# Embedding gathers of the later batch tiles moved into a hardware loop on the GpSimd queue, with tile-store accounting unified on one semaphore pair

A Trainium2 kernel in raw Bass, reviewed for correctness before it was run.

## The reference

~~~python
import numpy as np
import jax
import jax.numpy as jnp
def _softmax(x, axis=-1):
    return jax.nn.softmax(x, axis=axis)
def _gelu(x):
    return jax.nn.gelu(x, approximate=True)
def _silu(x):
    return jax.nn.silu(x)
def _sigmoid(x):
    return jax.nn.sigmoid(x)
def _layernorm(x, axis=-1, eps=1e-05):
    m = jnp.mean(x, axis=axis, keepdims=True)
    v = jnp.var(x, axis=axis, keepdims=True)
    return (x - m) / jnp.sqrt(v + eps)
def _scatter_add(tgt, idx, src, axis=0):
    return tgt.at[idx].add(src)
def _segment_sum(src, seg, n):
    return jax.ops.segment_sum(src, seg, n)
kernel_name = 'mk_dlrm_tower_d1_rec_r8_d8b130'
def setup_inputs(seed: int=0):
    np.random.seed(seed)
    _w = jnp.asarray
    def _rec_inputs():
        import jax
        import jax.numpy as jnp
        _tk = jax.random.key(seed)
        dense_ctx = jax.random.normal(jax.random.fold_in(_tk, 190), (1024, 16), jnp.float32)
        ids = jnp.stack([jax.random.randint(jax.random.fold_in(_tk, 200 + f), (1024,), 0, v, jnp.int32) for f, v in enumerate([125000, 1250, 1000, 1000, 1000, 125000, 12500, 1250, 1250, 1000, 125000, 12500, 125000, 1000, 12500, 1000, 1250, 1000, 125000, 1250, 1000, 1000, 1250, 1250])], axis=1)
        tbl_0 = 0.05 * jax.random.normal(jax.random.fold_in(_tk, 500 + 0), (125000, 16), jnp.float32)
        tbl_1 = 0.05 * jax.random.normal(jax.random.fold_in(_tk, 500 + 1), (1250, 16), jnp.float32)
        tbl_2 = 0.05 * jax.random.normal(jax.random.fold_in(_tk, 500 + 2), (1000, 16), jnp.float32)
        tbl_3 = 0.05 * jax.random.normal(jax.random.fold_in(_tk, 500 + 3), (1000, 16), jnp.float32)
        tbl_4 = 0.05 * jax.random.normal(jax.random.fold_in(_tk, 500 + 4), (1000, 16), jnp.float32)
        tbl_5 = 0.05 * jax.random.normal(jax.random.fold_in(_tk, 500 + 5), (125000, 16), jnp.float32)
        tbl_6 = 0.05 * jax.random.normal(jax.random.fold_in(_tk, 500 + 6), (12500, 16), jnp.float32)
        tbl_7 = 0.05 * jax.random.normal(jax.random.fold_in(_tk, 500 + 7), (1250, 16), jnp.float32)
        tbl_8 = 0.05 * jax.random.normal(jax.random.fold_in(_tk, 500 + 8), (1250, 16), jnp.float32)
        tbl_9 = 0.05 * jax.random.normal(jax.random.fold_in(_tk, 500 + 9), (1000, 16), jnp.float32)
        tbl_10 = 0.05 * jax.random.normal(jax.random.fold_in(_tk, 500 + 10), (125000, 16), jnp.float32)
        tbl_11 = 0.05 * jax.random.normal(jax.random.fold_in(_tk, 500 + 11), (12500, 16), jnp.float32)
        tbl_12 = 0.05 * jax.random.normal(jax.random.fold_in(_tk, 500 + 12), (125000, 16), jnp.float32)
        tbl_13 = 0.05 * jax.random.normal(jax.random.fold_in(_tk, 500 + 13), (1000, 16), jnp.float32)
        tbl_14 = 0.05 * jax.random.normal(jax.random.fold_in(_tk, 500 + 14), (12500, 16), jnp.float32)
        tbl_15 = 0.05 * jax.random.normal(jax.random.fold_in(_tk, 500 + 15), (1000, 16), jnp.float32)
        tbl_16 = 0.05 * jax.random.normal(jax.random.fold_in(_tk, 500 + 16), (1250, 16), jnp.float32)
        tbl_17 = 0.05 * jax.random.normal(jax.random.fold_in(_tk, 500 + 17), (1000, 16), jnp.float32)
        tbl_18 = 0.05 * jax.random.normal(jax.random.fold_in(_tk, 500 + 18), (125000, 16), jnp.float32)
        tbl_19 = 0.05 * jax.random.normal(jax.random.fold_in(_tk, 500 + 19), (1250, 16), jnp.float32)
        tbl_20 = 0.05 * jax.random.normal(jax.random.fold_in(_tk, 500 + 20), (1000, 16), jnp.float32)
        tbl_21 = 0.05 * jax.random.normal(jax.random.fold_in(_tk, 500 + 21), (1000, 16), jnp.float32)
        tbl_22 = 0.05 * jax.random.normal(jax.random.fold_in(_tk, 500 + 22), (1250, 16), jnp.float32)
        tbl_23 = 0.05 * jax.random.normal(jax.random.fold_in(_tk, 500 + 23), (1250, 16), jnp.float32)
        _rk = jax.random.fold_in(_tk, 7)
        W_top1 = 0.0693375 * jax.random.normal(jax.random.fold_in(_tk, 801), (208, 512), jnp.float32)
        W_top2 = 0.0441942 * jax.random.normal(jax.random.fold_in(_tk, 802), (512, 256), jnp.float32)
        W_top3 = 0.0625 * jax.random.normal(jax.random.fold_in(_tk, 803), (256, 1), jnp.float32)
        b_top1 = jnp.zeros((512,), jnp.float32)
        b_top2 = jnp.zeros((256,), jnp.float32)
        return (dense_ctx, ids, tbl_0, tbl_1, tbl_2, tbl_3, tbl_4, tbl_5, tbl_6, tbl_7, tbl_8, tbl_9, tbl_10, tbl_11, tbl_12, tbl_13, tbl_14, tbl_15, tbl_16, tbl_17, tbl_18, tbl_19, tbl_20, tbl_21, tbl_22, tbl_23, W_top1, b_top1, W_top2, b_top2, W_top3)
    dense_ctx, ids, tbl_0, tbl_1, tbl_2, tbl_3, tbl_4, tbl_5, tbl_6, tbl_7, tbl_8, tbl_9, tbl_10, tbl_11, tbl_12, tbl_13, tbl_14, tbl_15, tbl_16, tbl_17, tbl_18, tbl_19, tbl_20, tbl_21, tbl_22, tbl_23, W_top1, b_top1, W_top2, b_top2, W_top3 = _rec_inputs()
    def _L0_rec_setup():
        import jax, jax.numpy as jnp
        import numpy as np
        B, F, D = (512, 24, 16)
        LAYER_SIZES = [64, 64, 64]
        def _cin_forward(X0, Ws):
            F_ = X0.shape[1]
            Xk = X0
            outs = []
            for W in Ws:
                H_prev = Xk.shape[1]
                Wr = W.reshape(F_, H_prev, W.shape[1])
                Xk = jnp.einsum('bfd,bhd,fho->bod', X0, Xk, Wr)
                outs.append(Xk.sum(axis=2))
            return jnp.concatenate(outs, axis=1)
        key = jax.random.key(seed)
        k0, k1, k2, k3 = jax.random.split(key, 4)
        X0 = jax.random.normal(k0, (B, F, D), dtype=jnp.float32)
        prev = F
        Ws = []
        for k, h in zip((k1, k2, k3), LAYER_SIZES):
            Ws.append(jax.random.normal(k, (prev * F, h), dtype=jnp.float32) * 0.01)
            prev = h
        return {'X0': X0, 'W0': Ws[0], 'W1': Ws[1], 'W2': Ws[2]}
    _L0_rec_all = _L0_rec_setup()
    _L0_rec_in = {k: v for k, v in _L0_rec_all.items() if k in ('W0', 'W1', 'W2')}
    del _L0_rec_all
    return {'dense_ctx': dense_ctx, 'ids': ids, 'tbl_0': tbl_0, 'tbl_1': tbl_1, 'tbl_2': tbl_2, 'tbl_3': tbl_3, 'tbl_4': tbl_4, 'tbl_5': tbl_5, 'tbl_6': tbl_6, 'tbl_7': tbl_7, 'tbl_8': tbl_8, 'tbl_9': tbl_9, 'tbl_10': tbl_10, 'tbl_11': tbl_11, 'tbl_12': tbl_12, 'tbl_13': tbl_13, 'tbl_14': tbl_14, 'tbl_15': tbl_15, 'tbl_16': tbl_16, 'tbl_17': tbl_17, 'tbl_18': tbl_18, 'tbl_19': tbl_19, 'tbl_20': tbl_20, 'tbl_21': tbl_21, 'tbl_22': tbl_22, 'tbl_23': tbl_23, 'W_top1': W_top1, 'b_top1': b_top1, 'W_top2': W_top2, 'b_top2': b_top2, 'W_top3': W_top3, 'L0_rec_W0': _L0_rec_in['W0'], 'L0_rec_W1': _L0_rec_in['W1'], 'L0_rec_W2': _L0_rec_in['W2']}
def reference(dense_ctx, ids, tbl_0, tbl_1, tbl_2, tbl_3, tbl_4, tbl_5, tbl_6, tbl_7, tbl_8, tbl_9, tbl_10, tbl_11, tbl_12, tbl_13, tbl_14, tbl_15, tbl_16, tbl_17, tbl_18, tbl_19, tbl_20, tbl_21, tbl_22, tbl_23, W_top1, b_top1, W_top2, b_top2, W_top3, L0_rec_W0, L0_rec_W1, L0_rec_W2):
    import jax
    import jax.numpy as jnp
    def _L0_rec_ref(X0, W0, W1, W2):
        import jax, jax.numpy as jnp
        import numpy as np
        B, F, D = (512, 24, 16)
        LAYER_SIZES = [64, 64, 64]
        def _cin_forward(X0, Ws):
            F_ = X0.shape[1]
            Xk = X0
            outs = []
            for W in Ws:
                H_prev = Xk.shape[1]
                Wr = W.reshape(F_, H_prev, W.shape[1])
                Xk = jnp.einsum('bfd,bhd,fho->bod', X0, Xk, Wr)
                outs.append(Xk.sum(axis=2))
            return jnp.concatenate(outs, axis=1)
        return _cin_forward(X0, (W0, W1, W2))
    e = jnp.stack([tbl_0[ids[:, 0]], tbl_1[ids[:, 1]], tbl_2[ids[:, 2]], tbl_3[ids[:, 3]], tbl_4[ids[:, 4]], tbl_5[ids[:, 5]], tbl_6[ids[:, 6]], tbl_7[ids[:, 7]], tbl_8[ids[:, 8]], tbl_9[ids[:, 9]], tbl_10[ids[:, 10]], tbl_11[ids[:, 11]], tbl_12[ids[:, 12]], tbl_13[ids[:, 13]], tbl_14[ids[:, 14]], tbl_15[ids[:, 15]], tbl_16[ids[:, 16]], tbl_17[ids[:, 17]], tbl_18[ids[:, 18]], tbl_19[ids[:, 19]], tbl_20[ids[:, 20]], tbl_21[ids[:, 21]], tbl_22[ids[:, 22]], tbl_23[ids[:, 23]]], axis=1)
    z = _L0_rec_ref(e, L0_rec_W0, L0_rec_W1, L0_rec_W2)
    z = z.reshape(z.shape[0], -1)
    h = jnp.concatenate([z, dense_ctx], axis=1)
    h = jnp.maximum(h @ W_top1 + b_top1, 0.0)
    h = jnp.maximum(h @ W_top2 + b_top2, 0.0)
    y = h @ W_top3
    return y
_drawn_inputs = setup_inputs
def setup_inputs(seed=0):
    import zlib
    import numpy as np
    out = dict(_drawn_inputs(seed))
    spreads = {'b_top1': (0.0, 0.1), 'b_top2': (0.0, 0.1)}
    factors = {'tbl_0': 8.0,
     'tbl_1': 8.0,
     'tbl_2': 8.0,
     'tbl_3': 8.0,
     'tbl_4': 8.0,
     'tbl_5': 8.0,
     'tbl_6': 8.0,
     'tbl_7': 8.0,
     'tbl_8': 8.0,
     'tbl_9': 8.0,
     'tbl_10': 8.0,
     'tbl_11': 8.0,
     'tbl_12': 8.0,
     'tbl_13': 8.0,
     'tbl_14': 8.0,
     'tbl_15': 8.0,
     'tbl_16': 8.0,
     'tbl_17': 8.0,
     'tbl_18': 8.0,
     'tbl_19': 8.0,
     'tbl_20': 8.0,
     'tbl_21': 8.0,
     'tbl_22': 8.0,
     'tbl_23': 8.0,
     'L0_rec_W0': 8.0,
     'L0_rec_W1': 8.0,
     'L0_rec_W2': 8.0}
    for name, (base, spread) in spreads.items():
        noise = np.random.default_rng([zlib.crc32(name.encode()), seed]).standard_normal(out[name].shape)
        drawn = base * np.exp(spread * noise) if base else spread * noise
        out[name] = jnp.asarray(drawn.astype(out[name].dtype))
    for name, factor in factors.items():
        out[name] = (out[name] * factor).astype(out[name].dtype)
    return out
~~~

## The kernel before

This version passed the check below.

~~~python
from contextlib import ExitStack
import concourse.bass as bass
from concourse import mybir
F32 = mybir.dt.float32
ALU = mybir.AluOpType
ACT = mybir.ActivationFunctionType
AX = mybir.AxisListType
BATCH, F, D, H, DENSE = 1024, 24, 16, 64, 16
M1, M2 = 512, 256
TILE_ROWS = 128
TILES = BATCH // TILE_ROWS
UNITS = 2 * TILES
W = 4
GROUPS = UNITS // W
ROWS_U = TILE_ROWS // 2
COLS = ROWS_U * D
HALF = COLS // 2
RB = 8
KB = HALF // 128
FR, HR = 8, 16
NI, NJ = F // FR, H // HR
NP2 = NI * NJ
J3 = F // 2 + 1
ROWS_Q = KB * RB
GQ = W * ROWS_Q
GROWS = 2 * GQ
QUARTERS = 4
ZR = 5
AS = 3
WARM = (40, 8, 8, 30)
STORES = 16 * 2
PER_SLOT = NI + NP2
def made_x1(u, i):
    return i + 1 if u == 0 else NI + PER_SLOT * (u - 1) + i + 1
def made_x2(u, n):
    return NI + PER_SLOT * u + (NI if u + 1 < UNITS else 0) + n + 1
def uses(u):
    return u // 2 + 1
def cin_tower(nc, dense_t, ids, tables, w0a, w0b, w1, w2, wt1, bt1, wt2, bt2, wt3, ident, mask, pick, out):
    x0_dram = nc.dram_tensor("x0_scratch", [TILES, F + FR, 2 * COLS], F32, kind="Internal").ap()
    ctx = ExitStack()
    with ctx:
        def sb(name, shape, dt=F32):
            return ctx.enter_context(nc.sbuf_tensor(name, shape, dt))
        def bank(name, banks=1):
            return ctx.enter_context(nc.psum_tensor(name, [128, 512 * banks], F32))
        def sem(name):
            return ctx.enter_context(nc.semaphore(name))
        ids_sb = sb("ids_sb", [128, TILES * F], mybir.dt.int32)
        id_sb = sb("id_sb", [128, 128])
        mask_sb = sb("mask_sb", [128, RB])
        pick_sb = sb("pick_sb", [128, NJ, 128])
        w0_sb = sb("w0_sb", [128, NI, H])
        w0m_sb = sb("w0m_sb", [128, NI, H])
        w0s_sb = sb("w0s_sb", [128, NI, H])
        w1_sb = sb("w1_sb", [128, NI, NJ, H])
        w2_sb = sb("w2_sb", [128, F // 2, H])
        wt1a_sb = sb("wt1a_sb", [H + DENSE, M1])
        wt1b_sb = sb("wt1b_sb", [2 * H, M1])
        wt2_sb = sb("wt2_sb", [128, M1 // 128, M2])
        wt3_sb = sb("wt3_sb", [128, M2 // 128])
        bt1_sb = sb("bt1_sb", [128, M1 // 128])
        bt2_sb = sb("bt2_sb", [128, M2 // 128])
        x0_rows = [sb(f"x0_rows{p}", [128, F * D]) for p in range(2)]
        x0_quarters = [sb(f"x0_quarters{e}", [128, COLS // QUARTERS]) for e in range(2)]
        A = [[sb(f"A{a}{i}", [128, COLS]) for i in range(NI)] for a in range(AS)]
        C = [sb(f"C{i}", [128, COLS]) for i in range(NI)]
        Z = [sb(f"Z{r}", [128, COLS]) for r in range(ZR)]
        x1_sb = [sb(f"x1_sb{e}", [128, HALF]) for e in range(2)]
        x2_sb = sb("x2_sb", [128, HALF])
        x2_rows = sb("x2_rows", [128, KB, 128])
        x0_diag = [sb(f"x0_diag{e}", [128, 2 * KB, 2 * J3, RB]) for e in range(2)]
        G = sb("G", [128, J3, GROWS])
        z1_q = sb("z1_q", [128, BATCH // 2])
        dense_y = sb("dense_y", [2 * DENSE + 1, BATCH])
        dense_sb, y_sb = dense_y[0:DENSE, :], dense_y[2 * DENSE:2 * DENSE + 1, :]
        z1_dense = sb("z1_dense", [H + DENSE, GROWS])
        z23 = sb("z23", [128, GROWS])
        h1 = [sb(f"h1_{m}", [128, GROWS]) for m in range(M1 // 128)]
        h2 = [sb(f"h2_{m}", [128, GROWS]) for m in range(M2 // 128)]
        ps_b = [bank(f"ps_b{e}", 2) for e in range(2)]
        ps_x2, ps_x1, ps_tower = bank("ps_x2"), bank("ps_x1"), bank("ps_tower")
        ps_turn = bank("ps_turn")
        ids_in = sem("ids_in")
        gathered_part = [sem(f"gathered_part{i}") for i in range(NI)]
        gathered = [sem(f"gathered{p}") for p in range(2)]
        part_stored = [sem(f"part_stored{i}") for i in range(NI)]
        x0_stored = [sem(f"x0_stored{p}") for p in range(2)]
        ident_in, mask_in, pick_in, w0_in, w1_in, tower_in = (sem(n) for n in (
            "ident_in", "mask_in", "pick_in", "w0_in", "w1_in", "tower_in"))
        A_in = [[sem(f"A_in{a}{i}") for i in range(NI)] for a in range(AS)]
        C_in = [sem(f"C_in{i}") for i in range(NI)]
        quarters_in = [sem(f"quarters_in{e}") for e in range(2)]
        y_stored = sem("y_stored")
        z_used, b_made, x2_turned, x0_turned, g_summed = (sem(n) for n in (
            "z_used", "b_made", "x2_turned", "x0_turned", "g_summed"))
        z3_summed, h1_summed, h2_summed, y_summed = (sem(n) for n in (
            "z3_summed", "h1_summed", "h2_summed", "y_summed"))
        x1_copied, x2_copied, x2r_copied, diag_ready, g_copied = (sem(n) for n in (
            "x1_copied", "x2_copied", "x2r_copied", "diag_ready", "g_copied"))
        z12_ready, z3_ready, h1_ready, h2_ready, y_ready = (sem(n) for n in (
            "z12_ready", "z3_ready", "h1_ready", "h2_ready", "y_ready"))
        z_ready, z1_ready, w0_ready, diag_fixed = (sem(n) for n in ("z_ready", "z1_ready", "w0_ready", "diag_fixed"))
        def after(engine, semaphore, count):
            if count > 0:
                engine.wait_ge(semaphore, count)
        def wait_stored(engine, t):
            if t == 0:
                for i in range(NI):
                    engine.wait_ge(part_stored[i], STORES if i == 0 else 16)
            else:
                engine.wait_ge(x0_stored[t % 2], STORES * ((t + 1) // 2))
        block = ctx.enter_context(nc.Block())
        @block.gpsimd
        def _(pool):
            pool.wait_ge(ids_in, 16)
            def gather(t, f, landed):
                pool.indirect_dma_start(
                    out=x0_rows[t % 2][:, f * D:(f + 1) * D], out_offset=None, in_=tables[f],
                    in_offset=bass.IndirectOffsetOnAxis(ap=ids_sb[:, t * F + f:t * F + f + 1], axis=0),
                ).then_inc(landed, 16)
            for f in range(F):
                gather(0, f, gathered_part[f // FR])
            for t in range(1, TILES):
                if t >= 2:
                    wait_stored(pool, t - 2)
                for f in range(F):
                    gather(t, f, gathered[t % 2])
        @block.sync
        def _(sp):
            sp.dma_start(ids_sb[:, :], ids).then_inc(ids_in, 16)
            sp.dma_start(id_sb[:, :], ident).then_inc(ident_in, 16)
            sp.dma_start(mask_sb[:, :], mask).then_inc(mask_in, 16)
            sp.dma_start(w0_sb[:, :, :], w0a).then_inc(w0_in, 16)
            sp.dma_start(w0m_sb[:, :, :], w0b).then_inc(w0_in, 16)
            sp.dma_start(pick_sb[:, :, :], pick).then_inc(pick_in, 16)
            sp.dma_start(w1_sb[:, :, :, :], w1).then_inc(w1_in, 16)
            def store_rows(t, fs, at, stored):
                n = fs.stop - fs.start
                v = x0_dram[t:t + 1, at:at + n, :].rearrange("t f (b d) -> (t b) f d", d=D)
                src = x0_rows[t % 2][:, D * fs.start:D * fs.stop].rearrange("p (f d) -> p f d", d=D)
                sp.dma_start(v, src).then_inc(stored, 16)
            def rows_of(u, at, n):
                e = u % 2
                return x0_dram[u // 2:u // 2 + 1, at:at + n, COLS * e:COLS * (e + 1)]
            def load_a(u, i):
                sp.dma_start(A[u % AS][i][:, :], rows_of(u, FR * i, FR).to_broadcast([HR, FR, COLS]))\
                    .then_inc(A_in[u % AS][i], 16)
            def load_c(u, i):
                src = rows_of(u, FR * i, HR).rearrange("t f c -> (t f) c").unsqueeze(1)
                sp.dma_start(C[i][:, :], src.to_broadcast([HR, FR, COLS])).then_inc(C_in[i], 16)
            def load_quarters(u):
                src = rows_of(u, 0, F + FR).rearrange("t f (h c) -> (t f) h c", h=QUARTERS)
                sp.dma_start(x0_quarters[u % 2][:, :], src).then_inc(quarters_in[u % 2], 16)
            for i in range(NI):
                sp.wait_ge(gathered_part[i], 16 * FR)
                store_rows(0, slice(FR * i, FR * (i + 1)), FR * i, part_stored[i])
                if i == 0:
                    store_rows(0, slice(0, FR), F, part_stored[0])
                if i == 1:
                    sp.wait_ge(part_stored[0], STORES)
                    load_a(0, 0)
                    sp.wait_ge(part_stored[1], 16)
                    load_c(0, 0)
                    load_a(0, 1)
            sp.wait_ge(part_stored[2], 16)
            load_c(0, 1)
            load_a(0, 2)
            load_c(0, 2)
            for i in range(NI):
                load_a(1, i)
            for i in range(NI):
                sp.wait_ge(z_ready, made_x1(0, i))
                load_c(1, i)
            load_quarters(0)
            load_quarters(1)
            for dst, src in ((w2_sb[:, :, :], w2), (wt1a_sb[:, :], wt1[0]), (wt1b_sb[:, :], wt1[1]),
                             (wt2_sb[:, :, :], wt2), (wt3_sb[:, :], wt3), (bt1_sb[:, :], bt1),
                             (bt2_sb[:, :], bt2), (dense_sb[:, :], dense_t)):
                sp.dma_start(dst, src).then_inc(tower_in, 16)
            for u in range(2, UNITS):
                if u % 2 == 0:
                    sp.wait_ge(gathered[u // 2 % 2], 16 * F * ((u // 2 + 1) // 2))
                    store_rows(u // 2, slice(0, F), 0, x0_stored[u // 2 % 2])
                    store_rows(u // 2, slice(0, FR), F, x0_stored[u // 2 % 2])
                    wait_stored(sp, u // 2)
                for i in range(NI):
                    sp.wait_ge(z_ready, made_x1(u - 1, i))
                    load_c(u, i)
                for i in range(NI):
                    if u >= AS:
                        sp.wait_ge(z_ready, made_x2(u - AS, NP2 - NI + i))
                    load_a(u, i)
                sp.wait_ge(x0_turned, u - 1)
                load_quarters(u)
            sp.wait_ge(y_ready, GROUPS)
            sp.dma_start(out, y_sb[:, :]).then_inc(y_stored, 16)
            sp.wait_ge(y_stored, 16)
        @block.vector
        def _(dve):
            dve.wait_ge(mask_in, 16)
            for e in range(2):
                for k in range(2 * KB):
                    nc.vector.tensor_copy(x0_diag[e][:, k, F, :], mask_sb[:, :])
                last = nc.vector.memset(x0_diag[e][:, :, F + 1, :], 0.0)
            last.then_inc(diag_fixed, 1)
            dve.wait_ge(w0_in, 32)
            nc.vector.tensor_tensor(w0s_sb[:, :, :], w0_sb[:, :, :], w0m_sb[:, :, :], ALU.add)\
                .then_inc(w0_ready, 1)
            def cross1(u, i):
                s = made_x1(u, i) - 1
                dve.wait_ge(A_in[u % AS][i], 16 * (u // AS + 1))
                dve.wait_ge(C_in[i], 16 * (u + 1))
                after(dve, z_used, s - ZR + 1)
                nc.vector.tensor_tensor(Z[s % ZR][:, :], A[u % AS][i][:, :], C[i][:, :], ALU.mult).then_inc(z_ready, 1)
            def cross2(u, n):
                s, j, i = made_x2(u, n) - 1, n // NI, n % NI
                if i == 0:
                    dve.wait_ge(b_made, NJ * u + j + 1)
                after(dve, z_used, s - ZR + 1)
                nc.vector.tensor_tensor(Z[s % ZR][:, :], A[u % AS][i][:, :], ps_b[j % 2][:, :], ALU.mult)\
                    .then_inc(z_ready, 1)
            def sum_x1(u):
                dve.wait_ge(x1_copied, u + 1)
                nc.vector.tensor_reduce(
                    z1_q[:, u * ROWS_Q:(u + 1) * ROWS_Q],
                    x1_sb[u % 2][:, :].rearrange("p (b d) -> p b d", d=D), AX.X, ALU.add)\
                    .then_inc(z1_ready, 1)
            for i in range(NI):
                cross1(0, i)
            sum_x1(0)
            for u in range(UNITS):
                if u + 1 < UNITS:
                    for i in range(NI):
                        cross1(u + 1, i)
                for n in range(NP2):
                    cross2(u, n)
                    if n == 5 and u + 1 < UNITS:
                        sum_x1(u + 1)
        def mm(out, lhsT, rhs, start=True, stop=True):
            return nc.tensor.matmul(out, lhsT, rhs, start=start, stop=stop)
        @block.tensor
        def _(pe):
            def keep_warm(n):
                for _ in range(n):
                    nc.tensor.transpose(ps_tower[:, 0:128], id_sb[:, :], id_sb[:, :])
            def cross1(u, i):
                s = made_x1(u, i) - 1
                if i == 0:
                    after(pe, x1_copied, u)
                pe.wait_ge(z_ready, s + 1)
                for q in range(2):
                    m = mm(ps_x1[H * q:H * (q + 1), :], w0s_sb[:, i, :], Z[s % ZR][:, HALF * q:HALF * (q + 1)],
                           i == 0, i == NI - 1)
                m.then_inc(z_used, 1)
            def make_b(u, j):
                if j == 0:
                    pe.wait_ge(x1_copied, u + 1)
                if j >= 2:
                    pe.wait_ge(z_ready, made_x2(u, NI * (j - 2) + NI - 1))
                elif u > 0:
                    pe.wait_ge(z_ready, made_x2(u - 1, NI * (j + 2) + NI - 1))
                for q in range(2):
                    m = mm(ps_b[j % 2][:, HALF * q:HALF * (q + 1)], pick_sb[H * q:H * (q + 1), j, :],
                           x1_sb[u % 2][H * q:H * (q + 1), :])
                m.then_inc(b_made, 1)
            def cross2(u, n):
                s, j, i = made_x2(u, n) - 1, n // NI, n % NI
                if n == 0:
                    after(pe, x2_copied, u)
                pe.wait_ge(z_ready, s + 1)
                for q in range(2):
                    m = mm(ps_x2[H * q:H * (q + 1), :], w1_sb[:, i, j, :], Z[s % ZR][:, HALF * q:HALF * (q + 1)],
                           n == 0, n == NP2 - 1)
                m.then_inc(z_used, 1)
            def turn_x2(u):
                pe.wait_ge(x2_copied, u + 1)
                pe.wait_ge(diag_ready, u + 1)
                for k in range(KB):
                    last = nc.tensor.transpose(ps_turn[:, 128 * k:128 * (k + 1)],
                                               x2_sb[:, 128 * k:128 * (k + 1)], id_sb[:, :])
                last.then_inc(x2_turned, 1)
            def turn_x0(u):
                pe.wait_ge(quarters_in[u % 2], 16 * uses(u))
                after(pe, g_copied, 2 * u)
                for k in range(2):
                    last = nc.tensor.transpose(ps_turn[:, 128 * k:128 * (k + 1)],
                                               x0_quarters[u % 2][:, 128 * k:128 * (k + 1)], id_sb[:, :])
                last.then_inc(x0_turned, 1)
            def sum_g(u, q):
                if q == 0:
                    pe.wait_ge(x2r_copied, u + 1)
                else:
                    pe.wait_ge(g_copied, 2 * u + 1)
                for k in range(KB):
                    for par in range(2):
                        last = mm(ps_turn[H * par:H * (par + 1), J3 * RB * k:J3 * RB * (k + 1)],
                                  x2_rows[:, k, H * q:H * (q + 1)],
                                  x0_diag[u % 2][:, KB * q + k, par:2 * J3:2, :])
                last.then_inc(g_summed, 1)
            def sum_z3(g, js=range(F // 2)):
                if js[0] == 0:
                    pe.wait_ge(g_copied, 2 * W * (g + 1))
                    after(pe, y_ready, g)
                for j in js:
                    for q in range(2):
                        last = mm(ps_tower[H * (1 - q):H * (2 - q), 0:GQ], w2_sb[:, j, :],
                                  G[:, j, GQ * q:GQ * (q + 1)], j == 0, j == F // 2 - 1)
                if js[-1] == F // 2 - 1:
                    last.then_inc(z3_summed, 1)
            def sum_h1(g, m, banks=(ps_tower,)):
                if m == 0:
                    pe.wait_ge(z12_ready, 4 * (g + 1))
                    pe.wait_ge(z3_ready, 2 * (g + 1))
                if m >= len(banks):
                    pe.wait_ge(h1_ready, M1 // 128 * g + m + 1 - len(banks))
                ps = banks[m % len(banks)][:, 0:GROWS]
                mm(ps, wt1a_sb[:, 128 * m:128 * (m + 1)], z1_dense[:, :], True, False)
                mm(ps, wt1b_sb[:, 128 * m:128 * (m + 1)], z23[:, :], False, True).then_inc(h1_summed, 1)
            def sum_h2(g, m, banks=(ps_tower,)):
                pe.wait_ge(h1_ready, M1 // 128 * (g + 1))
                if m >= len(banks):
                    pe.wait_ge(h2_ready, M2 // 128 * g + m + 1 - len(banks))
                for k in range(M1 // 128):
                    last = mm(banks[m % len(banks)][:, 0:GROWS], wt2_sb[:, k, 128 * m:128 * (m + 1)],
                              h1[k][:, :], k == 0, k == M1 // 128 - 1)
                last.then_inc(h2_summed, 1)
            def sum_y(g):
                pe.wait_ge(h2_ready, M2 // 128 * (g + 1))
                for k in range(M2 // 128):
                    last = mm(ps_tower[0:1, 0:GROWS], wt3_sb[:, k:k + 1], h2[k][:, :], k == 0, k == M2 // 128 - 1)
                last.then_inc(y_summed, 1)
            def tower(g, w, n):
                if w == 0 and n in (8, 9, 10):
                    at = 4 * (n - 8)
                    sum_z3(g, range(at, at + F // 6))
                if w == 1 and n in (1, 5, 8):
                    sum_h1(g, (1, 5, 8).index(n))
                if (w, n) == (2, 1):
                    sum_h1(g, 3)
                if (w, n) == (2, 8):
                    sum_h2(g, 0)
                if (w, n) == (3, 1):
                    sum_h2(g, 1)
                if (w, n) == (3, 8):
                    sum_y(g)
            def slot(u):
                g, w = u // W, u % W
                if u == W:
                    pe.wait_ge(tower_in, 16 * 8)
                make_b(u, 1)
                if u + 1 < UNITS:
                    for i in range(NI):
                        cross1(u + 1, i)
                if u > 0:
                    turn_x2(u - 1)
                for n in range(NP2):
                    cross2(u, n)
                    if n == 2:
                        make_b(u, 2)
                    if u > 0 and n in (2, 4):
                        sum_g(u - 1, n // 2 - 1)
                    if n == 5:
                        make_b(u, 3)
                    if n == 6:
                        turn_x0(u)
                    if n == 9 and u + 1 < UNITS:
                        make_b(u + 1, 0)
                    if g > 0:
                        tower(g - 1, w, n)
            pe.wait_ge(ident_in, 16)
            pe.wait_ge(part_stored[1], 16)
            keep_warm(WARM[0])
            pe.wait_ge(w0_ready, 1)
            for i in range(NI):
                cross1(0, i)
                keep_warm(WARM[1 + i])
            pe.wait_ge(pick_in, 16)
            make_b(0, 0)
            pe.wait_ge(w1_in, 16)
            pe.wait_ge(diag_fixed, 1)
            for u in range(UNITS):
                slot(u)
            turn_x2(UNITS - 1)
            for q in range(2):
                sum_g(UNITS - 1, q)
            sum_z3(GROUPS - 1)
            for m in range(M1 // 128):
                sum_h1(GROUPS - 1, m, (ps_tower, ps_x1))
            for m in range(M2 // 128):
                sum_h2(GROUPS - 1, m, (ps_tower, ps_x1))
            sum_y(GROUPS - 1)
        @block.scalar
        def _(act):
            def copy_x1(u):
                act.wait_ge(z_used, made_x1(u, NI - 1))
                if u >= 2:
                    act.wait_ge(b_made, NJ * (u - 1))
                    act.wait_ge(z1_ready, u - 1)
                nc.scalar.copy(x1_sb[u % 2][:, :], ps_x1[:, :]).then_inc(x1_copied, 1)
            def copy_x2(u):
                act.wait_ge(z_used, made_x2(u, NP2 - 1))
                after(act, x2_turned, u)
                nc.scalar.copy(x2_sb[:, :], ps_x2[:, :]).then_inc(x2_copied, 1)
            def copy_x2_rows(u):
                act.wait_ge(x2_turned, u + 1)
                after(act, g_summed, 2 * u)
                nc.scalar.copy(x2_rows[:, :, :].rearrange("p k n -> p (k n)"), ps_turn[:, :])\
                    .then_inc(x2r_copied, 1)
            def spread_x0(u):
                act.wait_ge(x0_turned, u + 1)
                after(act, g_summed, 2 * (u - 1))
                for b in range(RB):
                    last = nc.scalar.activation(
                        x0_diag[u % 2][:, :, 0:F, b].rearrange("p (h k) f -> p k h f", k=2),
                        ps_turn[:, 0:256].rearrange("p (k f h) -> p k h f", k=2, h=QUARTERS)[:, :, :, 0:F],
                        ACT.Copy, scale=mask_sb[:, b:b + 1])
                last.then_inc(diag_ready, 1)
            def copy_g(u, q):
                g, w = u // W, u % W
                act.wait_ge(g_summed, 2 * u + q + 1)
                if w == 0 and q == 0:
                    after(act, z3_summed, g)
                    after(act, z12_ready, 4 * g)
                at = GQ * q + ROWS_Q * w
                nc.scalar.copy(
                    G[:, :, at:at + ROWS_Q].rearrange("p j (k b) -> p k j b", b=RB),
                    ps_turn[:, 0:KB * J3 * RB].rearrange("p (k j b) -> p k j b", k=KB, j=J3))\
                    .then_inc(g_copied, 1)
            def copy_z12(g):
                act.wait_ge(z1_ready, W * (g + 1))
                act.wait_ge(g_copied, 2 * W * (g + 1))
                after(act, h1_summed, M1 // 128 * g)
                for q in range(2):
                    nc.scalar.copy(z1_dense[0:H, GQ * q:GQ * (q + 1)],
                                   z1_q[H * q:H * (q + 1), GQ * g:GQ * (g + 1)]).then_inc(z12_ready, 1)
                nc.scalar.copy(z1_dense[H:H + DENSE, :], dense_sb[:, GROWS * g:GROWS * (g + 1)])\
                    .then_inc(z12_ready, 1)
                nc.scalar.copy(z23[0:H, :], G[0:H, J3 - 1, :]).then_inc(z12_ready, 1)
            def copy_z3(g):
                act.wait_ge(z3_summed, g + 1)
                for q in range(2):
                    nc.scalar.copy(z23[H:2 * H, GQ * q:GQ * (q + 1)], ps_tower[H * (1 - q):H * (2 - q), 0:GQ])\
                        .then_inc(z3_ready, 1)
            def relu_h1(g, m, banks=(ps_tower,)):
                act.wait_ge(h1_summed, M1 // 128 * g + m + 1)
                if m == 0:
                    after(act, h2_summed, M2 // 128 * g)
                nc.scalar.activation(h1[m][:, :], banks[m % len(banks)][:, 0:GROWS], ACT.Relu, bias=bt1_sb[:, m:m + 1])\
                    .then_inc(h1_ready, 1)
            def relu_h2(g, m, banks=(ps_tower,)):
                act.wait_ge(h2_summed, M2 // 128 * g + m + 1)
                if m == 0:
                    after(act, y_summed, g)
                nc.scalar.activation(h2[m][:, :], banks[m % len(banks)][:, 0:GROWS], ACT.Relu, bias=bt2_sb[:, m:m + 1])\
                    .then_inc(h2_ready, 1)
            def copy_y(g):
                act.wait_ge(y_summed, g + 1)
                nc.scalar.copy(y_sb[:, GROWS * g:GROWS * (g + 1)], ps_tower[0:1, 0:GROWS]).then_inc(y_ready, 1)
            def slot(u):
                g, w = u // W, u % W
                if u == W:
                    act.wait_ge(tower_in, 16 * 8)
                towers = g > 0
                if u > 0:
                    copy_x2(u - 1)
                if u + 1 < UNITS:
                    copy_x1(u + 1)
                if u > 0:
                    copy_x2_rows(u - 1)
                if towers and w == 1:
                    relu_h1(g - 1, 0)
                if towers and w == 2:
                    relu_h1(g - 1, 3)
                if towers and w == 3:
                    relu_h2(g - 1, 1)
                if u > 0:
                    for q in range(2):
                        copy_g(u - 1, q)
                if towers and w == 0:
                    copy_z12(g - 1)
                if towers and w == 1:
                    relu_h1(g - 1, 1)
                spread_x0(u)
                if towers and w == 0:
                    copy_z3(g - 1)
                if towers and w == 1:
                    relu_h1(g - 1, 2)
                if towers and w == 2:
                    relu_h2(g - 1, 0)
                if towers and w == 3:
                    copy_y(g - 1)
            copy_x1(0)
            act.wait_ge(mask_in, 16)
            for u in range(UNITS):
                slot(u)
            copy_x2(UNITS - 1)
            copy_x2_rows(UNITS - 1)
            for q in range(2):
                copy_g(UNITS - 1, q)
            copy_z12(GROUPS - 1)
            copy_z3(GROUPS - 1)
            for m in range(M1 // 128):
                relu_h1(GROUPS - 1, m, (ps_tower, ps_x1))
            for m in range(M2 // 128):
                relu_h2(GROUPS - 1, m, (ps_tower, ps_x1))
            copy_y(GROUPS - 1)
def kernel(**inputs):
    import numpy as np
    import concourse.bacc as bacc
    from concourse import mybir as mb
    from concourse.bass_utils import run_bass_kernel_spmd
    a = {k: np.asarray(v) for k, v in inputs.items()}
    w0 = a["L0_rec_W0"].reshape(F, F, H)
    w0a = np.zeros((HR, FR, NI, H), w0.dtype)
    w0b = np.zeros((HR, FR, NI, H), w0.dtype)
    for i in range(NI):
        for g in range(HR):
            w0a[g, :, i] = w0[FR * i:FR * (i + 1), (FR * i + g) % F]
            if g >= FR:
                w0b[g, :, i] = w0[(FR * i + g) % F, FR * i:FR * (i + 1)]
    w1 = a["L0_rec_W1"].reshape(NI, FR, HR, NJ, H).transpose(2, 1, 0, 3, 4)
    w2 = a["L0_rec_W2"].reshape(F // 2, 128, H).transpose(1, 0, 2)
    wt1 = a["W_top1"]
    pick = np.tile(np.repeat(np.eye(H, dtype=np.float32).reshape(H, HR, NJ).transpose(0, 2, 1), FR, axis=2), (2, 1, 1))
    arrays = {
        "dense_t": a["dense_ctx"].reshape(GROUPS, W, 2, ROWS_Q, DENSE).transpose(4, 0, 2, 1, 3).reshape(DENSE, BATCH),
        "ids": a["ids"].reshape(TILES, 128, F).transpose(1, 0, 2).reshape(128, TILES * F),
        "w0a": w0a.reshape(128, NI, H),
        "w0b": w0b.reshape(128, NI, H),
        "w1": w1.reshape(128, NI, NJ, H),
        "w2": w2,
        "wt1_z1_dense": np.concatenate([wt1[0:H], wt1[3 * H:]], axis=0),
        "wt1_z2_z3": wt1[H:3 * H],
        "bt1": a["b_top1"].reshape(M1 // 128, 128).transpose(1, 0),
        "wt2": a["W_top2"].reshape(M1 // 128, 128, M2).transpose(1, 0, 2),
        "bt2": a["b_top2"].reshape(M2 // 128, 128).transpose(1, 0),
        "wt3": a["W_top3"].reshape(M2 // 128, 128).transpose(1, 0),
        "ident": np.eye(128, dtype=np.float32),
        "mask": np.repeat(np.eye(RB, dtype=np.float32), 128 // RB, axis=0),
        "pick": pick,
    }
    for f in range(F):
        arrays[f"tbl_{f}"] = a[f"tbl_{f}"]
    nc = bacc.Bacc("TRN2", target_bir_lowering=False, num_devices=1)
    arrays = {k: np.ascontiguousarray(v) for k, v in arrays.items()}
    ap = {k: nc.dram_tensor(k, v.shape, mb.dt.from_np(v.dtype), kind="ExternalInput").ap()
          for k, v in arrays.items()}
    out = nc.dram_tensor("y", (1, BATCH), F32, kind="ExternalOutput").ap()
    cin_tower(nc, ap["dense_t"], ap["ids"], [ap[f"tbl_{f}"] for f in range(F)], ap["w0a"], ap["w0b"],
              ap["w1"], ap["w2"], (ap["wt1_z1_dense"], ap["wt1_z2_z3"]), ap["bt1"], ap["wt2"], ap["bt2"],
              ap["wt3"], ap["ident"], ap["mask"], ap["pick"], out)
    y = run_bass_kernel_spmd(nc, [arrays], core_ids=[0]).results[0]["y"]
    return y.reshape(GROUPS, 2, W, ROWS_Q).transpose(0, 2, 1, 3).reshape(BATCH, 1)
~~~

## The change

The gathers of tiles 2 to 7 are rolled into a three-trip GpSimd loop, so that the queue carries one loop body in place of six unrolled copies. Each half of the body copies its tile's 24 index columns from `ids_sb` into a fixed buffer `ids_tile[p]`, so the indirect DMAs keep static offset operands. Tile 0, whose stores are counted on `part_stored`, is credited to `x0_stored[0]` by the sync engine, so that one formula, `STORES * m`, serves every trip.

~~~diff
--- before.py
+++ after.py
@@ -46,8 +46,9 @@
             return ctx.enter_context(nc.psum_tensor(name, [128, 512 * banks], F32))
         def sem(name):
             return ctx.enter_context(nc.semaphore(name))
         ids_sb = sb("ids_sb", [128, TILES * F], mybir.dt.int32)
+        ids_tile = [sb(f"ids_tile{p}", [128, F], mybir.dt.int32) for p in range(2)]
         id_sb = sb("id_sb", [128, 128])
         mask_sb = sb("mask_sb", [128, RB])
         pick_sb = sb("pick_sb", [128, NJ, 128])
         w0_sb = sb("w0_sb", [128, NI, H])
@@ -91,8 +92,9 @@
         A_in = [[sem(f"A_in{a}{i}") for i in range(NI)] for a in range(AS)]
         C_in = [sem(f"C_in{i}") for i in range(NI)]
         quarters_in = [sem(f"quarters_in{e}") for e in range(2)]
         y_stored = sem("y_stored")
+        ids_ready, gathers_begun = sem("ids_ready"), sem("gathers_begun")
         z_used, b_made, x2_turned, x0_turned, g_summed = (sem(n) for n in (
             "z_used", "b_made", "x2_turned", "x0_turned", "g_summed"))
         z3_summed, h1_summed, h2_summed, y_summed = (sem(n) for n in (
             "z3_summed", "h1_summed", "h2_summed", "y_summed"))
@@ -103,30 +105,29 @@
         z_ready, z1_ready, w0_ready, diag_fixed = (sem(n) for n in ("z_ready", "z1_ready", "w0_ready", "diag_fixed"))
         def after(engine, semaphore, count):
             if count > 0:
                 engine.wait_ge(semaphore, count)
-        def wait_stored(engine, t):
-            if t == 0:
-                for i in range(NI):
-                    engine.wait_ge(part_stored[i], STORES if i == 0 else 16)
-            else:
-                engine.wait_ge(x0_stored[t % 2], STORES * ((t + 1) // 2))
         block = ctx.enter_context(nc.Block())
         @block.gpsimd
         def _(pool):
             pool.wait_ge(ids_in, 16)
-            def gather(t, f, landed):
+            def gather(ids_of, p, f, landed):
                 pool.indirect_dma_start(
-                    out=x0_rows[t % 2][:, f * D:(f + 1) * D], out_offset=None, in_=tables[f],
-                    in_offset=bass.IndirectOffsetOnAxis(ap=ids_sb[:, t * F + f:t * F + f + 1], axis=0),
+                    out=x0_rows[p][:, f * D:(f + 1) * D], out_offset=None, in_=tables[f],
+                    in_offset=bass.IndirectOffsetOnAxis(ap=ids_of[:, f:f + 1], axis=0),
                 ).then_inc(landed, 16)
             for f in range(F):
-                gather(0, f, gathered_part[f // FR])
-            for t in range(1, TILES):
-                if t >= 2:
-                    wait_stored(pool, t - 2)
-                for f in range(F):
-                    gather(t, f, gathered[t % 2])
+                gather(ids_sb[:, 0:F], 0, f, gathered_part[f // FR])
+            for f in range(F):
+                gather(ids_sb[:, F:2 * F], 1, f, gathered[1])
+            with pool.Fori(1, TILES // 2) as m:
+                for p in range(2):
+                    pool.wait_ge(x0_stored[p], STORES * m)
+                    pool.tensor_copy(ids_tile[p][:, :], ids_sb[:, bass.ds((2 * m + p) * F, F)]).then_inc(ids_ready, 1)
+                    pool.wait_ge(ids_ready, 2 * m + p - 1)
+                    pool.sem_inc(gathers_begun, 1)
+                    for f in range(F):
+                        gather(ids_tile[p], p, f, gathered[p])
         @block.sync
         def _(sp):
             sp.dma_start(ids_sb[:, :], ids).then_inc(ids_in, 16)
             sp.dma_start(id_sb[:, :], ident).then_inc(ident_in, 16)
@@ -166,8 +167,9 @@
             sp.wait_ge(part_stored[2], 16)
             load_c(0, 1)
             load_a(0, 2)
             load_c(0, 2)
+            sp.sem_inc(x0_stored[0], STORES)
             for i in range(NI):
                 load_a(1, i)
             for i in range(NI):
                 sp.wait_ge(z_ready, made_x1(0, i))
@@ -179,12 +181,13 @@
                              (bt2_sb[:, :], bt2), (dense_sb[:, :], dense_t)):
                 sp.dma_start(dst, src).then_inc(tower_in, 16)
             for u in range(2, UNITS):
                 if u % 2 == 0:
-                    sp.wait_ge(gathered[u // 2 % 2], 16 * F * ((u // 2 + 1) // 2))
-                    store_rows(u // 2, slice(0, F), 0, x0_stored[u // 2 % 2])
-                    store_rows(u // 2, slice(0, FR), F, x0_stored[u // 2 % 2])
-                    wait_stored(sp, u // 2)
+                    t = u // 2
+                    sp.wait_ge(gathered[t % 2], 16 * F * ((t + 1) // 2))
+                    store_rows(t, slice(0, F), 0, x0_stored[t % 2])
+                    store_rows(t, slice(0, FR), F, x0_stored[t % 2])
+                    sp.wait_ge(x0_stored[t % 2], STORES * (t // 2 + 1))
                 for i in range(NI):
                     sp.wait_ge(z_ready, made_x1(u - 1, i))
                     load_c(u, i)
                 for i in range(NI):
~~~

## The check

The check is the build for the chip, then a run in the instruction-level simulator with its race detector on. The run must end, and the outputs must be finite and agree with the reference within bounds. The ways it can end:

A. it passes
B. a data race: two accesses to the same memory (SBUF, PSUM or DRAM) that nothing orders, a PSUM bank conflict among them
C. a semaphore race: a wait that different increments can meet, or an increment or clear that is not ordered with a wait and can change what the wait sees
D. deadlock or hang: instructions wait on each other for ever, whether the build finds the cycle, the simulator stops, or the run times out
E. NaN or inf turns up in an output or on the way
F. wrong values: finite, but they differ from the reference by more than the check allows
G. a read of memory that was never written or still holds another tile's data, or an access out of bounds
H. the build refuses the kernel: no space, an operand or instruction that the hardware rules do not allow, or a check of the builder such as low-precision accumulation
I. the chip stops the program with an error

## The review, before the run

**Row buffers `x0_rows[p]`.** Gathers write them and SP's stores read them. For m = 1, 2, 3 and p = 0, 1 the loop handles t = 2m + p = 2..7, provided the end of `Fori(1, TILES // 2)` is exclusive. Before tile t is gathered, the stores of tile t-2 must have finished.
- `x0_stored[0]` gets 32 from `sp.sem_inc(x0_stored[0], STORES)`. Tiles 2, 4 and 6 bring it to 64, 96 and 128. Pool waits for 32, 64 and 96, which stand for tiles 0, 2 and 4.
- `x0_stored[1]` reaches 32, 64, 96 and 128 after tiles 1, 3, 5 and 7. Pool waits for 32, 64 and 96, which stand for tiles 1, 3 and 5.

**The credit for tile 0.** SP has already passed `part_stored[0] >= STORES`, `part_stored[1] >= 16` and `part_stored[2] >= 16` when it reaches the `sem_inc`. All four stores of tile 0 have therefore landed. A sequencer increment is sound here because it publishes only waits that the same sequencer has passed. It does not stand for in-flight engine work.

**SP's own waits.** `STORES * (t // 2 + 1)` gives 32, 64, 64, 96, 96, 128, 128 for t = 1..7. These equal the totals above, including the offset of 32 on even tiles. The `gathered` waits are 384·((t+1)//2). `gathered[1]` starts with tile 1 and `gathered[0]` with tile 2, so the counts are unchanged.

**Ambiguous waits.** Could a store of tile 2 satisfy Pool's wait for 32 on `x0_stored[0]`? No. That store needs `gathered[0] >= 384`, which needs Pool past that wait. Each wait level needs every increment issued so far, and the next increments follow the wait. The two stores of a tile share a semaphore, but every wait needs both.

**`ids_tile[p]`, read after write.** The copy carries `.then_inc(ids_ready, 1)`, and Pool waits for `2 * m + p - 1`, which is 1, 2, 3, 4, 5, 6 over the six copies. The indirect DMAs read the offsets only after the copy has finished. This wait is needed, because queue order alone does not order Q7 cores.

**`ids_tile[p]`, write after read.** The copy for t overwrites indices used by the gathers of t-2. Those 24 gathers complete on `gathered[p]`, SP waits for all of them before it stores, and Pool waits for the store. The previous version relied on the same chain for successive gathers into `x0_rows[p]`.

**Indices.** `bass.ds((2 * m + p) * F, F)` starts at 48..168 and ends by 192, the width of `ids_sb`. The column order matches the host layout `t * F + f`. Tables stay static per `f`. Ids are below 125000, so a copy through fp32 would still be exact.

**Deadlock.** Pool's first loop wait needs the credit, which SP issues before any wait on `z_ready`. Tiles 0 and 1 are gathered without a store wait. Later trips follow the old dependency pattern: the store of t-2 comes before the gather of t, which comes before the store of t. No cycle appears.

**`gathers_begun`.** It rises to 6 and nothing waits on it, so it is harmless. It does put a plain semaphore instruction between a register-valued wait and the first indirect DMA.

**Space.** The two new tiles add 192 bytes per partition to roughly 144 KiB, well under the limit. There are two extra semaphores. PSUM, DVE, PE and ACT code is untouched, so values and bank ordering there are as before.

**Least trust.** `x0_stored[0]` now mixes a sequencer increment with DMA increments. The Trainium skill's DMA page advises a dedicated semaphore that is 0 at first DMA use, and here it is 32. The value is a multiple of 16, and SP issues the credit before the first store on that semaphore, so the arithmetic holds. Only a strict tool rule would object. The other tool risk is support for register expressions in `wait_ge` and in the copy's source slice.

Chances: A 0.76, B 0.03, C 0.06, D 0.04, E 0.005, F 0.02, G 0.01, H 0.07, I 0.005.

Forecast: A

## The result

The version passed the check. It also gave the right result on a Trainium2 chip.

## An earlier try

An earlier version of this change failed with a data race:

~~~text
RaceCondition: Single-core race (core 0)
WRITE(ids_tile) without proper synchronization with prior op READ(ids_tile) that updates gathered0 to 16, but this WRITE only waited on gathered0 >= 0.
Prior Instruction I-219 :  PL DMACopy out=[dt.float32@x0_rows0_set:[[384, 128], [1, 16]]] in=[dt.float32@tbl_0_set:[[16, 125000], [1, 16]], dt.int32@ids_tile_set:[[24, 128], [1, 1]], R[Pool_last_index_217]] queue=qPoolDynamic mode=Copy oob_is_err=True cce_op=AluOpType.bypass single_packet=False ant_dge_precooked=False  update:S[gathered0]+=16
Current Instruction I-290 :  PL TensorCopy out=[dt.int32@ids_tile_set:[[24, 128], [1, 24]]] in=[dt.int32@ids_sb_set:R[Pool_tmp_297][[192, 128], [1, 24]]]  update:S[ids_ready]++1
~~~

From that version to this one:

~~~diff
--- before.py
+++ after.py
@@ -47,7 +47,7 @@
         def sem(name):
             return ctx.enter_context(nc.semaphore(name))
         ids_sb = sb("ids_sb", [128, TILES * F], mybir.dt.int32)
-        ids_tile = sb("ids_tile", [128, F], mybir.dt.int32)
+        ids_tile = [sb(f"ids_tile{p}", [128, F], mybir.dt.int32) for p in range(2)]
         id_sb = sb("id_sb", [128, 128])
         mask_sb = sb("mask_sb", [128, RB])
         pick_sb = sb("pick_sb", [128, NJ, 128])
@@ -93,7 +93,7 @@
         C_in = [sem(f"C_in{i}") for i in range(NI)]
         quarters_in = [sem(f"quarters_in{e}") for e in range(2)]
         y_stored = sem("y_stored")
-        ids_ready = sem("ids_ready")
+        ids_ready, gathers_begun = sem("ids_ready"), sem("gathers_begun")
         z_used, b_made, x2_turned, x0_turned, g_summed = (sem(n) for n in (
             "z_used", "b_made", "x2_turned", "x0_turned", "g_summed"))
         z3_summed, h1_summed, h2_summed, y_summed = (sem(n) for n in (
@@ -122,10 +122,11 @@
             with pool.Fori(1, TILES // 2) as m:
                 for p in range(2):
                     pool.wait_ge(x0_stored[p], STORES * m)
-                    pool.tensor_copy(ids_tile[:, :], ids_sb[:, bass.ds((2 * m + p) * F, F)]).then_inc(ids_ready, 1)
+                    pool.tensor_copy(ids_tile[p][:, :], ids_sb[:, bass.ds((2 * m + p) * F, F)]).then_inc(ids_ready, 1)
                     pool.wait_ge(ids_ready, 2 * m + p - 1)
+                    pool.sem_inc(gathers_begun, 1)
                     for f in range(F):
-                        gather(ids_tile, p, f, gathered[p])
+                        gather(ids_tile[p], p, f, gathered[p])
         @block.sync
         def _(sp):
             sp.dma_start(ids_sb[:, :], ids).then_inc(ids_in, 16)
~~~

## Which parts matter

Each of these was run through the same check:

- the change without its part at lines 107 to 112 (from `def wait_stored(engine, t):`) of the kernel before: passed the check

## Why

**The index buffers are the riskiest place, and the earlier try shows why.** That version had one `ids_tile` for both halves of the loop body. The tool reported a write of `ids_tile` against a gather that "updates gathered0 to 16". Tiles 0 and 1 do not count on `gathered[0]`, so 16 is tile 2's first gather, at m = 1, p = 0.

The unordered write is the copy for tile 3, at m = 1, p = 1. Any later copy follows Pool's wait for `x0_stored[0]` at 64, which already implies `gathered[0]` at 384. The wait just before tile 3's copy is on `x0_stored[1]` at 32, which stands for tile 1's stores, and no earlier wait of Pool covers tile 2's gathers. Those gathers were still free to read their offsets.

**With `ids_tile[p]`, the copy for tile t overwrites only the indices of tile t-2.** The orders then chain:
- Tile t-2's 24 gathers raise `gathered[p]` by 384.
- SP passes `sp.wait_ge(gathered[t % 2], 16 * F * ((t + 1) // 2))` before it stores that tile.
- Pool passes `pool.wait_ge(x0_stored[p], STORES * m)` before it copies.

For tile 4 the wait is 64: 32 of credit and 32 from tile 2's stores. For tile 5 it is 64 from tiles 1 and 3. On the first trip there is no earlier reader, because tiles 0 and 1 take their offsets from `ids_sb`. The same chain protects `x0_rows[p]`.

**The credit has to be present, and in its place.** `sp.sem_inc(x0_stored[0], STORES)` follows SP's waits on `part_stored[0]` at 32, `part_stored[1]` at 16 and `part_stored[2]` at 16, so tile 0's four stores have landed.
- Without the credit, Pool at m = 1, p = 0 would wait for 32 that only tile 2's stores could supply. SP would wait for tile 2's gathers, which stand after Pool's wait: a deadlock (not run).
- With the credit before those waits, tile 2's gathers could overwrite rows still being stored (not run).

**The copy is ordered before its readers.** `pool.wait_ge(ids_ready, 2 * m + p - 1)` gives 1 to 6 over the six copies. One less would let the first gathers read offsets not yet written (not run).

**The store totals agree with SP's waits.** `STORES * (t // 2 + 1)` gives 32, 64, 64, 96, 96, 128, 128 for tiles 1 to 7. Each is the full total at that point.

**The part left out decides little.** Keeping `wait_stored` also passed. The changed code calls it nowhere, so its removal is only tidying.

**One question stays open.** Two things changed between the failing try and this version: the split buffer and `pool.sem_inc(gathers_begun, 1)`. Nothing waits on `gathers_begun`, so it cannot order the reported read and write; the split puts them in different buffers. The earlier try, which lacked the increment, got as far as the race report. Whether the increment serves another need is not shown, because no run has the split buffer without it. No run removes the wait on `ids_ready` either.

## On a chip

The version also gave the right result on a Trainium2 chip, so the register-valued slice, the loop and the credited semaphore worked there at least once. The Trainium skill's DMA page asks that a DMA semaphore be 0 at first DMA use, and `x0_stored[0]` is 32; the result shows no harm from that here, but it is not a proof for other kernels. One right result does not try every timing, so the ordering still rests on the waits in the code.

## The review in hindsight

The forecast was right. The deciding step was the write-after-read trace: "The copy for t overwrites indices used by the gathers of t-2", followed by the chain from `gathered[p]` through SP's store to `x0_stored[p]`. With one buffer the same trace would have ended at tile t-1, which that chain does not cover, and the earlier try failed exactly there. The review did not say that the split by p is what makes the distance two.

The count of the credit for tile 0 was also worked through to the end, with the three `part_stored` waits named and the totals set against both engines' waits.

Calling `gathers_begun` "harmless" was correct for the ordering, since nothing waits on it. Whether it is also superfluous remains open.

## What to carry to other kernels

When unrolled code becomes a loop with a small staging buffer, find every reader of the old contents and check that the waits before the rewrite cover the completion of all of them. A wait for tile t-2 does not protect a buffer that tile t-1 still reads through DMAs in flight.

When one engine credits a semaphore on behalf of earlier transfers, check that it has already waited for all of them. Then recount every later wait with the offset included.
